# A change to a kernel

A Trainium2 kernel in raw Bass. Each change is traced through the code before it is run; then its result is given, and at the end why.

## The inputs

From the reference program:

~~~python
kernel_name = 'mk_recurrent_d1_jaxref_r4_39b83b'
_drawn_inputs = setup_inputs
def setup_inputs(seed: int=0):
    np.random.seed(seed)
    _w = jnp.asarray
    def _L0_attn_setup():
        import jax, jax.numpy as jnp
        import numpy as np
        import math
        DIM = 256
        HEADS = 16
        HEAD_DIM = DIM // HEADS
        B, N = (1, 1024)
        key = jax.random.key(seed)
        k1, k2, k3, k4 = jax.random.split(key, 4)
        content = jax.random.normal(k1, (B, N, DIM), dtype=jnp.float32)
        Wq = jnp.eye(DIM, dtype=jnp.float32) + 0.02 * jax.random.normal(k2, (DIM, DIM), dtype=jnp.float32)
        Wk = jnp.eye(DIM, dtype=jnp.float32) + 0.02 * jax.random.normal(k3, (DIM, DIM), dtype=jnp.float32)
        Wv = jnp.eye(DIM, dtype=jnp.float32) + 0.02 * jax.random.normal(k4, (DIM, DIM), dtype=jnp.float32)
        return {'content': content, 'Wq': Wq, 'Wk': Wk, 'Wv': Wv}
    _L0_attn_in = _L0_attn_setup()
    def _L0_ffn_setup():
        import jax, jax.numpy as jnp
        import numpy as np
        BLOCK = 16
        _GRID = jnp.array([0.0, 0.5, 1.0, 1.5, 2.0, 3.0, 4.0, 6.0], dtype=jnp.float32)
        _MID = jnp.array([0.25, 0.75, 1.25, 1.75, 2.5, 3.5, 5.0], dtype=jnp.float32)
        def fp4_quant_dequant(x):
            shape = x.shape
            xb = x.reshape(shape[:-1] + (shape[-1] // BLOCK, BLOCK))
            scale = jnp.max(jnp.abs(xb), axis=-1, keepdims=True) / 6.0
            scale = jnp.maximum(scale, jnp.float32(1e-12))
            xn = xb / scale
            idx = jnp.searchsorted(_MID, jnp.abs(xn))
            q = _GRID[idx] * jnp.sign(xn) * scale
            return q.reshape(shape)
        def fp4_linear(x, w):
            xq = fp4_quant_dequant(x)
            wq = fp4_quant_dequant(w)
            return jnp.einsum('bsk,nk->bsn', xq, wq)
        key = jax.random.key(seed)
        k1, k2, k3, k4 = jax.random.split(key, 4)
        H, I = (256, 704)
        x = jax.random.normal(k1, (4, 1024, H), dtype=jnp.float32)
        w_gate = jax.random.normal(k2, (I, H), dtype=jnp.float32) * 0.02
        w_up = jax.random.normal(k3, (I, H), dtype=jnp.float32) * 0.02
        w_down = jax.random.normal(k4, (H, I), dtype=jnp.float32) * 0.02
        return {'x': x, 'w_gate': w_gate, 'w_up': w_up, 'w_down': w_down}
    _L0_ffn_in = _L0_ffn_setup()
    _d = {'L0_attn_content': _L0_attn_in['content'], 'L0_attn_Wq': _L0_attn_in['Wq'], 'L0_attn_Wk': _L0_attn_in['Wk'], 'L0_attn_Wv': _L0_attn_in['Wv'], 'L0_ffn_w_gate': _L0_ffn_in['w_gate'], 'L0_ffn_w_up': _L0_ffn_in['w_up'], 'L0_ffn_w_down': _L0_ffn_in['w_down']}
    _x0 = _d['L0_attn_content']
    _d['L0_attn_content'] = jax.random.normal(jax.random.fold_in(jax.random.key(seed), 1), (4, 2048, 256), dtype=_x0.dtype)
    del _x0
    return _d
def setup_inputs(seed=0):
    import zlib
    import numpy as np
    out = dict(_drawn_inputs(seed))
    spreads = {}
    factors = {'L0_attn_Wq': 8.0,
     'L0_attn_Wk': 8.0,
     'L0_attn_Wv': 8.0,
     'L0_ffn_w_gate': 8.0,
     'L0_ffn_w_up': 8.0,
     'L0_ffn_w_down': 8.0}
    for name, (base, spread) in spreads.items():
        noise = np.random.default_rng([zlib.crc32(name.encode()), seed]).standard_normal(out[name].shape)
        drawn = base * np.exp(spread * noise) if base else spread * noise
        out[name] = jnp.asarray(drawn.astype(out[name].dtype))
    for name, factor in factors.items():
        out[name] = (out[name] * factor).astype(out[name].dtype)
    return out
~~~

## The kernel

This version passes the check below. Parts that the changes do not touch are left out, as marked.

~~~python
from contextlib import ExitStack
import concourse.bass as bass
from concourse import mybir
ALU = mybir.AluOpType
ACT = mybir.ActivationFunctionType
AX = mybir.AxisListType
F32 = mybir.dt.float32
BF16 = mybir.dt.bfloat16
I32 = mybir.dt.int32
P = 128
HEADS = 16
QB = 16
# ... lines 13 to 23 left out
        self.QT = self.N // P
        self.HD = self.D // HEADS
# ... lines 26 to 29 left out
        self.BH = self.B * HEADS
# ... lines 31 to 34 left out
def prepare(nc, s, t, dram):
    with ExitStack() as ctx:
        def sb(name, shape, dt):
            return ctx.enter_context(nc.sbuf_tensor(name, shape, dt))
        def sem(name):
            return ctx.enter_context(nc.semaphore(name))
# ... lines 41 to 51 left out
        turned = [ctx.enter_context(nc.psum_tensor(f"w_turned{i}", [P, 8 * P], F32)) for i in range(4)]
# ... lines 53 to 68 left out
        def _(sp):
# ... lines 70 to 81 left out
        def _(pool):
# ... lines 83 to 91 left out
        def _(dve):
# ... lines 93 to 109 left out
            for b in range(s.B):
                dve.wait_ge(x_loaded[b], 16)
                for i in range(b * s.QT, (b + 1) * s.QT):
                    last = dve.bn_stats(stats[:, i, :], t["xg"][:, i * D:(i + 1) * D])
# ... lines 114 to 138 left out
        def _(pe):
            pe.wait_ge(ident_step, 4)
            pe.wait_ge(w_quantised, 1)
            for n, (kind, a, c, src) in enumerate(turns()):
                if n >= 4:
                    pe.wait_ge(w_copied, n - 3)
                for r in range(FFC):
                    rows = P if r < FFC - 1 else FFR
                    if kind == "in":
                        last = pe.transpose(turned[n % 4][:, r * P:(r + 1) * P], src[:, r, c * P:(c + 1) * P], t["ident"][:])
                    else:
                        last = pe.transpose(turned[n % 4][0:rows, r * P:(r + 1) * P], src[:, a, r * P:r * P + rows], t["ident"][:])
                last.then_inc(w_turned, 1)
        @block.scalar
        def _(act):
# ... lines 154 to 164 left out
def project(nc, s, t, dram):
    with ExitStack() as ctx:
        def sb(name, shape, dt):
            return ctx.enter_context(nc.sbuf_tensor(name, shape, dt))
        def sem(name):
            return ctx.enter_context(nc.semaphore(name))
        D, DC, HD = s.D, s.DC, s.HD
        TG = 4
        W = TG * P
# ... lines 174 to 179 left out
        ps_x = ctx.enter_context(nc.psum_tensor("ps_x", [P, DC * W], F32))
        ps_qk = [ctx.enter_context(nc.psum_tensor(f"ps_qk{i}", [P, DC * W], F32)) for i in range(2)]
        ps_v = ctx.enter_context(nc.psum_tensor("ps_v", [P, TG * D], F32))
# ... lines 183 to 197 left out
        def _(dve):
# ... lines 199 to 204 left out
            with dve.Fori(0, STEPS // 2) as i:
                for p in range(2):
                    g = 2 * i + p
                    dve.wait_ge(xT_turned, g)
                    for k in range(TG):
                        tile = g * TG + k
                        last = dve.tensor_scalar(xn[:, p, k * D:(k + 1) * D], t["xg"][:, bass.ds(tile * D, D)],
# ... lines 212 to 224 left out
        def _(pe):
            pe.sem_inc(xT_turned, 1)
            pe.sem_inc(v_ready, 1)
            with pe.Fori(0, STEPS // 2) as i:
                for p in range(2):
# ... lines 230 to 232 left out
                    for c in range(DC):
                        for k in range(TG):
                            last = pe.transpose(ps_x[:, c * W + k * P:c * W + (k + 1) * P],
# ... lines 236 to 238 left out
                    for w in range(2):
                        pe.wait_ge(rest_ready, 2 * g + w)
                        for m in range(DC):
                            for c in range(DC):
                                last = pe.matmul(ps_qk[w][:, m * W:(m + 1) * W], t["w_qkv"][:, w, c, m * P:(m + 1) * P],
# ... lines 244 to 246 left out
                    for k in range(TG):
                        for c in range(DC):
                            last = pe.matmul(ps_v[:, k * D:(k + 1) * D], xnT[:, p, c, k * P:(k + 1) * P],
# ... lines 250 to 252 left out
        def _(act):
# ... lines 254 to 268 left out
        def _(pool):
# ... lines 270 to 278 left out
        def _(sp):
# ... lines 280 to 293 left out
def feed_forward(nc, s, t, dram):
    with ExitStack() as ctx:
        def sb(name, shape, dt):
            return ctx.enter_context(nc.sbuf_tensor(name, shape, dt))
        def sem(name):
            return ctx.enter_context(nc.semaphore(name))
        D, DC, FF, FFC, FFR, HALF = s.D, s.DC, s.FF, s.FFC, s.FFR, s.HALF
# ... lines 301 to 317 left out
        ps_x = ctx.enter_context(nc.psum_tensor("ps_fx", [P, 512], F32))
        ps_h = ctx.enter_context(nc.psum_tensor("ps_fh", [P, 8 * P], F32))
        ps_o = ctx.enter_context(nc.psum_tensor("ps_fo", [P, 512], F32))
# ... lines 321 to 340 left out
        def _(dve):
# ... lines 342 to 354 left out
            def steps_of_x(i, p):
# ... lines 356 to 358 left out
                dve.tensor_scalar(xmagic[:, p], xmagic[:, p], 1.0, HALF_STEP, ALU.max, ALU.mult).then_inc(x_magic, 1)
            def hidden(i, p):
# ... lines 361 to 363 left out
                dve.tensor_tensor(h[:, p].rearrange("p (a n) -> p a n", a=2), ps_up[:, :, 0:HALF],
                                  gated[:, p].rearrange("p (a n) -> p a n", a=2), ALU.mult).then_inc(h_chain, 1)
# ... lines 366 to 368 left out
                dve.tensor_scalar(hsc[:, p, 1], hsc[:, p, 0], 1.0 / 6.0, SCALE_FLOOR, ALU.mult, ALU.max).then_inc(h_chain, 1)
                dve.wait_ge(h_chain, H0 + HC * i + 3)
                dve.reciprocal(hsc[:, p, 2], hsc[:, p, 1]).then_inc(h_chain, 1)
                dve.wait_ge(h_chain, H0 + HC * i + 4)
                dve.tensor_scalar(hsc[:, p, 2], hsc[:, p, 2], TIES_DOWN, None, ALU.mult).then_inc(h_chain, 1)
            def steps_of_h(i, p):
# ... lines 375 to 377 left out
                dve.tensor_scalar(hmagic[:, p], hmagic[:, p], 1.0, HALF_STEP, ALU.max, ALU.mult).then_inc(h_magic, 1)
            def result(i, p):
                dve.wait_ge(out_silu, i + 1)
                dve.tensor_scalar(t["xg"][:, bass.ds(i * D, D)], g_out[:, p], 1.0, None, ALU.mult).then_inc(g_step, 1)
            def step(i, p, x=True, h=True, o=True):
                if x:
                    normalise(i + 1, 1 - p)
                if h:
                    hidden(i, p)
                if x:
                    steps_of_x(i + 1, 1 - p)
                if o:
                    result(i - 1, 1 - p)
                if h:
                    steps_of_h(i, p)
            dve.sem_inc(h_chain, H0)
            step(-1, 1, h=False, o=False)
            step(0, 0, o=False)
            with dve.Fori(0, T // 2 - 1) as j:
                for p in (1, 0):
                    step(2 * j + (1 if p else 2), p)
            step(T - 1, 1, x=False)
            step(T, 0, x=False, h=False)
        @block.gpsimd
        def _(pool):
            def scale_x(i, p):
                pool.wait_ge(x_chain, XC * i + XC)
                pool.tensor_tensor(split_blocks(xv[:, p]), split_blocks(xn[:, p]), per_block(xsc[:, p, 2]), ALU.mult).then_inc(x_scaled, 1)
            def round_x(i, p):
                pool.wait_ge(x_magic, 2 * i + 2)
                pool.tensor_tensor(xv[:, p], xv[:, p], xmagic[:, p], ALU.add).then_inc(xq_step, 1)
# ... lines 409 to 412 left out
                pool.tensor_tensor(split_blocks(xq[:, p]), split_blocks(xv[:, p]), per_block(xsc[:, p, 1]), ALU.mult).then_inc(xq_step, 1)
            def scale_h(i, p):
                pool.wait_ge(h_chain, H0 + HC * i + HC)
                pool.tensor_tensor(split_blocks(h[:, p]), split_blocks(h[:, p]), per_block(hsc[:, p, 2]), ALU.mult).then_inc(h_scaled, 1)
            def round_h(i, p):
                pool.wait_ge(h_magic, 2 * i + 2)
                pool.tensor_tensor(h[:, p], h[:, p], hmagic[:, p], ALU.add).then_inc(hq_step, 1)
# ... lines 420 to 423 left out
                pool.tensor_tensor(split_blocks(hq[:, p]), split_blocks(h[:, p]), per_block(hsc[:, p, 1]), ALU.mult).then_inc(hq_step, 1)
            def step(i, p, x=True, h=True, o=True):
                if x:
                    scale_x(i + 1, 1 - p)
                if x:
                    round_x(i + 1, 1 - p)
                if h:
                    scale_h(i, p)
                if h:
                    round_h(i, p)
# ... lines 434 to 436 left out
            step(-1, 1, h=False, o=False)
            step(0, 0, o=False)
            with pool.Fori(0, T // 2 - 1) as j:
                for p in (1, 0):
                    step(2 * j + (1 if p else 2), p)
            step(T - 1, 1, x=False)
            step(T, 0, x=False, h=False)
        @block.tensor
        def _(pe):
            def turn_x(i, p):
                pe.wait_ge(xq_step, 3 * i + 9)
                pe.wait_ge(xqT_ready, i)
                for c in range(DC):
                    last = pe.transpose(ps_x[:, c * P:(c + 1) * P], xq[:, p, c * P:(c + 1) * P], t["ident"][:])
                last.then_inc(xq_turned, 1)
            def gate_up(i, p):
                pe.wait_ge(xqT_ready, i + 1)
                pe.wait_ge(h_chain, HC * i)
                for w, ps in enumerate((ps_gate, ps_up)):
                    for a in range(2):
                        for c in range(DC):
                            last = pe.matmul(ps[:, a, 0:HALF], xqT[:, p, c * P:(c + 1) * P],
                                             t["w_in"][:, c, (2 * w + a) * HALF:(2 * w + a + 1) * HALF],
                                             start=(c == 0), stop=(c == DC - 1))
                    last.then_inc(up_done, 1)
            def turn_h(i, p):
                pe.wait_ge(hq_step, 3 * i + 9)
                pe.wait_ge(hqT_ready, 2 * i)
                for c in range(FFC):
                    rows = P if c < FFC - 1 else FFR
                    last = pe.transpose(ps_h[0:rows, c * P:(c + 1) * P], hq[:, p, c * P:c * P + rows], t["ident"][:])
                last.then_inc(hq_turned, 1)
            def down(i, p):
                pe.wait_ge(hqT_ready, 2 * i + 2)
                pe.wait_ge(out_silu, i)
                for c in range(FFC):
                    rows = P if c < FFC - 1 else FFR
                    last = pe.matmul(ps_o[:, 0:D], hqT[0:rows, p, c, :], t["w_out"][0:rows, c, :],
                                     start=(c == 0), stop=(c == FFC - 1))
                last.then_inc(out_done, 1)
            def step(i, p, x=True, h=True, o=True):
                if x:
                    turn_x(i + 1, 1 - p)
                if o:
                    turn_h(i - 1, 1 - p)
                if o:
                    down(i - 1, 1 - p)
                if x:
                    gate_up(i + 1, 1 - p)
            pe.sem_inc(xq_turned, 2)
            pe.sem_inc(hq_turned, 2)
            step(-1, 1, h=False, o=False)
            step(0, 0, o=False)
            with pe.Fori(0, T // 2 - 1) as j:
                for p in (1, 0):
                    step(2 * j + (1 if p else 2), p)
            step(T - 1, 1, x=False)
            step(T, 0, x=False, h=False)
        @block.scalar
        def _(act):
            def copy_x(i, p):
                act.wait_ge(xq_turned, i + 3)
                act.wait_ge(up_done, 2 * i)
                act.activation(xqT[:, p], ps_x[:, 0:D], ACT.Copy).then_inc(xqT_ready, 1)
            def gate(i, p):
                act.wait_ge(up_done, 2 * i + 1)
                act.wait_ge(h_chain, HC * i)
                act.activation(gated[:, p].rearrange("p (a n) -> p a n", a=2), ps_gate[:, :, 0:HALF], ACT.Silu).then_inc(gate_silu, 1)
            def copy_h(i, p):
                act.wait_ge(hq_turned, i + 3)
                act.wait_ge(out_done, i)
                act.activation(hqT[:, p, 0:FFC - 1, :], ps_h[:, 0:(FFC - 1) * P].rearrange("p (c n) -> p c n", n=P), ACT.Copy).then_inc(hqT_ready, 1)
                act.activation(hqT[0:FFR, p, FFC - 1, :], ps_h[0:FFR, (FFC - 1) * P:FFC * P], ACT.Copy).then_inc(hqT_ready, 1)
            def result(i, p):
                act.wait_ge(out_done, i + 1)
                act.wait_ge(g_step, i)
                act.activation(g_out[:, p], ps_o[:, 0:D], ACT.Silu).then_inc(out_silu, 1)
            def step(i, p, x=True, h=True, o=True):
                if o:
                    copy_h(i - 1, 1 - p)
                if x:
                    copy_x(i + 1, 1 - p)
                if o:
                    result(i - 1, 1 - p)
                if x:
                    gate(i + 1, 1 - p)
            step(-1, 1, h=False, o=False)
            step(0, 0, o=False)
            with act.Fori(0, T // 2 - 1) as j:
                for p in (1, 0):
                    step(2 * j + (1 if p else 2), p)
            step(T - 1, 1, x=False)
            step(T, 0, x=False, h=False)
def attention(nc, s, t, dram):
    with ExitStack() as ctx:
        def sb(name, shape, dt):
            return ctx.enter_context(nc.sbuf_tensor(name, shape, dt))
        def sem(name):
            return ctx.enter_context(nc.semaphore(name))
        N, QT, HD, BH, D = s.N, s.QT, s.HD, s.BH, s.D
        PR = 6 * HD
        BANK = 512
        BANKS = N // BANK
# ... lines 540 to 546 stand in the diff
        v = sb("v", [P, BUFS, QT, 32], F32)
        negmax = sb("negmax", [P, BUFS, BANKS, QT], F32)
        negall = sb("negall", [P, BUFS, QT], F32)
        nrest = sb("nrest", [P, QT], F32)
        nparts = sb("nparts", [P, P // QT, QT], BF16)
        nrows = sb("nrows", [3 * QT, P], BF16)
        behind = sb("behind", [P, BUFS, BANKS, QT], F32)
        lower = sb("lower", [P, BANKS, QT], F32)
        bsum = sb("bsum", [P, BANKS, QT], F32)
        probs = sb("probs", [P, PROW, QT, P], F32)
        masked = sb("masked", [P, PROW, 2, P], F32)
        causal = sb("causal", [P, 2, P], F32)
        zeros = sb("zeros", [P, QT], F32)
        ones_17 = sb("ones_17", [P, 32], F32)
        o_sb = sb("o_sb", [P, BANK], F32)
        r_sb = sb("r_sb", [P, SLOTS, CG, 18], F32)
        den = sb("den", [P, SLOTS, CG], F32)
        y = sb("y", [P, SLOTS, CG, HD], F32)
        ps_scan = ctx.enter_context(nc.psum_tensor("ps_scan", [P, BANKS * BANK], F32))
        ps_t = [ctx.enter_context(nc.psum_tensor(f"ps_t{n}", [P, BANK], F32)) for n in range(TB)]
        ps_o = ctx.enter_context(nc.psum_tensor("ps_o", [P, BANK], F32))
        order_of_tiles = [0, 1, 4, 15, 5, 14, 6, 13, 7, 12, 8, 11, 9, 10, 2, 3]
        units = []
        for q in order_of_tiles:
            free = (q + 1) * P // BANK
            b = 0
            while b < BANKS:
                n = 2 if b % 2 == 0 and b + 2 <= free else 1
                units.append((q, b, n))
                b += n
        U = len(units)
        def first_behind(u):
            q, b, n = units[u]
            return max((q + 1) * P, b * BANK)
        sums = [first_behind(u) < (units[u][1] + units[u][2]) * BANK for u in range(U)]
        NSUM = sum(sums)
        def owner(u):
            _, b, n = units[u]
            for back in range(u - 1, u - 1 - U, -1):
                _, b2, n2 = units[back % U]
                if b2 < b + n and b < b2 + n2:
                    return back % U, back < 0
# ... lines 589 to 618 stand in the diff
        scanned = sem("scanned")
        max_ready = sem("max_ready")
        sum_ready = sem("sum_ready")
        negall_ready = sem("negall_ready")
# ... lines 623 to 628 stand in the diff
        applied = sem("applied")
        o_copied = sem("o_copied")
        behind_step = sem("behind_step")
# ... lines 632 to 647 stand in the diff
            def load(i, n):
                b, h = i // HEADS, i % HEADS
                cols, toks = bass.ds(h * HD, HD), bass.ds(b * N, N)
                for r, (q_part, k_part) in enumerate(((0, 0), (0, 1), (0, 2), (1, 0), (1, 1), (2, 0))):
                    for dst, w, part in ((qT[n], 0, q_part), (kT[n], 1, k_part)):
                        sp.dma_start(dst[r * HD:(r + 1) * HD, :], dram["qk"][w, part, cols, toks]).then_inc(loaded[n], 16)
# ... lines 654 to 676 stand in the diff
            pool.memset(zeros[:], 0.0).then_inc(consts, 1)
            pool.memset(causal[:], 1.0).then_inc(consts, 1)
            pool.memset(ones_17[:], 0.0).then_inc(consts, 1)
            pool.memset(nparts[:], 0.0).then_inc(consts, 1)
            pool.wait_ge(consts, CONSTS - 1)
            pool.memset(ones_17[:, HD + 1:HD + 2], 1.0)
            pool.affine_select(out=causal[:, 0], in_=causal[:, 0], compare_op=ALU.is_ge, fill=0.0, base=0,
                               pattern=[[1, P]], channel_multiplier=-1)
            pool.affine_select(out=causal[:, 1], in_=causal[:, 1], compare_op=ALU.is_gt, fill=0.0, base=0,
                               pattern=[[-1, P]], channel_multiplier=1).then_inc(consts, 1)
            pool.wait_ge(consts, CONSTS)
            def split(i, n):
# ... lines 689 to 695 stand in the diff
                pool.wait_ge(split_step, at + 2)
# ... lines 697 to 713 stand in the diff
                pool.wait_ge(behind_step, at + 2)
# ... lines 715 to 721 stand in the diff
                pool.wait_ge(y_step, at + 2)
                pool.tensor_tensor(den[:, :, 0], den[:, :, 0], r_sb[:, :, CG - 1, HD + 1], ALU.add).then_inc(y_step, 1)
                pool.wait_ge(inverse_ready, i + 1)
                pool.tensor_tensor(y[:], r_sb[:, :, :, 0:HD], den[:].unsqueeze(3).to_broadcast([P, SLOTS, CG, HD]), ALU.mult).then_inc(y_step, 1)
                cols = t["xg"][:, bass.ds((i // HEADS) * (QT * D) + (i % HEADS) * HD, QT * D)] \
# ... lines 727 to 782 stand in the diff
                        pe.wait_ge(max_ready, U * h + o + 1)
                for a in range(b, b + banks):
# ... lines 785 to 805 stand in the diff
                    slot = j // CG + (1 if g <= diagonal else 0)
# ... lines 807 to 848 stand in the diff
                act.wait_ge(max_ready, U * i + u + 1)
# ... lines 850 to 887 stand in the diff
            LAG = 1
            steps(act, step)
def finish(nc, s, t, dram):
    with ExitStack() as ctx:
        W = s.QT * s.D
        x = ctx.enter_context(nc.sbuf_tensor("x_again", [P, 2, W], F32))
        x_loaded = [ctx.enter_context(nc.semaphore(f"x_again_loaded{p}")) for p in range(2)]
        added = ctx.enter_context(nc.semaphore("added"))
        out_stored = ctx.enter_context(nc.semaphore("out_stored"))
        block = ctx.enter_context(nc.Block())
        @block.sync
        def _(sp):
            for b in range(s.B):
                if b >= 2:
                    sp.wait_ge(added, b - 1)
                sp.dma_start(x[:, b % 2].rearrange("p (i d) -> p i d", d=s.D),
                             dram["x"][b].rearrange("(i p) d -> p i d", p=P)).then_inc(x_loaded[b % 2], 16)
        @block.vector
        def _(dve):
            for b in range(s.B):
                dve.wait_ge(x_loaded[b % 2], 16 * (b // 2 + 1))
                part = t["xg"][:, b * W:(b + 1) * W]
                dve.tensor_tensor(part, part, x[:, b % 2], ALU.add).then_inc(added, 1)
        @block.scalar
        def _(act):
            for b in range(s.B):
# ... lines 914 to 917 left out
def causal_attention_times_fp4_ffn(nc, x, wq, wk, wv, w_gate, w_up, w_down, out):
    s = Shapes(x, w_gate)
    dram = {
        "x": x, "w_qkv": (wq, wk, wv), "w_gate": w_gate, "w_up": w_up, "w_down": w_down, "out": out,
        "qk": nc.dram_tensor("qk_parts", [2, 3, s.D, s.TOKENS], BF16, kind="Internal").ap(),
        "v": nc.dram_tensor("v_rows", [s.B, HEADS, P, s.QT * 32], F32, kind="Internal").ap(),
    }
    with ExitStack() as ctx:
        def sb(name, shape, dt):
            return ctx.enter_context(nc.sbuf_tensor(name, shape, dt))
        t = {
            "xg": sb("xg", [P, s.TILES * s.D + s.D], F32),
            "ident": sb("ident", [P, P], F32), "ident_bf": sb("ident_bf", [P, P], BF16),
# ... lines 931 to 942 left out
def kernel(**inputs):
# ... lines 944 to 949 left out
    for name in _INS:
        a = _np.ascontiguousarray(inputs[name])
        arrays[f"in_{name}_dram"] = a
        args.append(nc.dram_tensor(f"in_{name}_dram", a.shape, _mybir.dt.from_np(a.dtype), kind="ExternalInput").ap())
    shape = inputs["L0_attn_content"].shape
    args.append(nc.dram_tensor("out_0_dram", shape, _mybir.dt.float32, kind="ExternalOutput").ap())
# ... lines 956 to 958 left out
~~~

## The check

Each version is built for the chip and then run in the instruction-level simulator with its race detector on. The run must end, and the outputs must be finite and agree with the reference within bounds. A version can fail by a data race, a semaphore race, a deadlock, NaN or inf, wrong values, a read of memory that it has not written, or a refusal by the build. The simulator fills memory that was never written with NaN and refuses most reads of bytes that still belong to an earlier tile.

## Change 1, to the kernel above

~~~diff
--- before.py
+++ after.py
@@ -540,7 +540,7 @@
         CG = 4
         SLOTS = QT // CG
         BUFS = 3
-        PROW = 3
+        PROW = 4
         TB = 3
         qT = [sb(f"qT{n}", [PR + 3, N], BF16) for n in range(BUFS)]
         kT = [sb(f"kT{n}", [PR + 3, N], BF16) for n in range(BUFS)]
@@ -589,30 +589,56 @@
         chunks = [(j, a, min(4, QT - a)) for j in range(QT) for a in range(j, QT, 4)]
         K = len(chunks)
         last_chunk = [max(k for k in range(K) if chunks[k][0] == j) for j in range(QT)]
-        TK = K + 2
-        assert TK % TB == 0
-        ROWS_AT, FROM, TO = 3, 9, U - 8
+        FROM, ROWS_AT = 10, 3
         order = []
-        k = 0
+        after = {}
+        for j in range(QT):
+            after.setdefault(last_chunk[j] + TB, []).append(("apply", j))
+        after.setdefault(K + 4, []).append(("copy", 0))
+        after.setdefault(K + 7, []).append(("turn", 0))
+        after.setdefault(K + 10, []).append(("result", 0))
         for u in range(U):
-            order.append(("unit", u))
+            order.append(("unit", u, 0))
             if u == ROWS_AT:
-                order.append(("rows", 0))
-            while k < K and k < (u + 1 - FROM) * K / (TO - FROM):
-                for j in range(QT):
-                    if last_chunk[j] == k - TB:
-                        order.append(("apply", j))
-                order.append(("chunk", k))
-                k += 1
-            if u == TO + 1:
-                order += [("apply", j) for j in range(QT) if last_chunk[j] >= K - TB]
-            if u == TO + 2:
-                order.append(("copy", 0))
-            if u == TO + 4:
-                order.append(("turn", 0))
-            if u == TO + 6:
-                order.append(("result", 0))
-        assert k == K
+                order.append(("rows", 0, 1))
+            for k in range(-K, K):
+                if u <= FROM + k * U / K < u + 1:
+                    now, back = (k, 1) if k >= 0 else (k + K, 2)
+                    order += [(what, j, back) for what, j in after.get(now, [])]
+                    if back == 1:
+                        order += [(what, j, 2) for what, j in after.get(now + K, [])]
+                    order.append(("chunk", now, back))
+        assert sum(x[0] == "chunk" for x in order) == K and sum(x[0] == "apply" for x in order) == QT
+        assert [x[0] for x in order].count("result") == 1
+        full = [x for x in order if x[0] in ("rows", "chunk", "turn")]
+        FRONT = [x for x in full if x[2] == 1]
+        TAIL = [x for x in full if x[2] == 2]
+        TK = len(full)
+        assert TK % TB == 0 and full[-TB:] == FRONT[-TB:] and TK % TB == 0
+        assert [x for x in full if x[0] == "chunk" and x[2] == 1] == full[full.index(FRONT[1]):-1] + full[-1:] or \
+            [x[0] for x in full[full.index(FRONT[1]):]].count("turn") == 1
+        def turn(step, what, k, back):
+            known = isinstance(step, int)
+            seq = FRONT if known and step == 1 else TAIL if known and step == BH + 1 else full
+            at = seq.index((what, k, back))
+            own = sum(x[0] != "turn" for x in seq[:at])
+            if known and step == 1:
+                return at, own, at % TB
+            return (len(FRONT) + TK * (step - 2) + at, len(FRONT) + (TK - 1) * (step - 2) + own,
+                    (len(FRONT) + at) % TB)
+        def turn_before(step, what, k, back):
+            known = isinstance(step, int)
+            seq = FRONT if known and step == 1 else TAIL if known and step == BH + 1 else full
+            at = seq.index((what, k, back)) - TB
+            if at >= 0:
+                other, at_step = seq[at], step
+            elif known and step == 1:
+                return None
+            else:
+                other, at_step = full[at], step - 1
+                if known and step == 2:
+                    other = FRONT[at]
+            return other[0], turn(at_step, *other)[1]
         LOADS = 13
         loaded = [sem(f"loaded{n}") for n in range(BUFS)]
         consts = sem("consts")
@@ -623,6 +649,7 @@
         split_step = sem("split_step")
         turned = sem("turned")
         turn_read = sem("turn_read")
+        result_read = sem("result_read")
         rows_set = [sem(f"rows_set{n}") for n in range(BUFS)]
         lower_ready = sem("lower_ready")
         mask_ready = sem("mask_ready")
@@ -632,16 +659,25 @@
         y_step = sem("y_step")
         inverse_ready = sem("inverse_ready")
         NS, NB, NY = 5, 3, 5
-        A0 = QT + 1
         CONSTS = 7 + BUFS
         def start(eng, semaphore, value):
             eng.sem_inc(semaphore, value)
+        def wait(eng, semaphore, value):
+            if not isinstance(value, int) or value > 0:
+                eng.wait_ge(semaphore, value)
+        def exists(head):
+            return not isinstance(head, int) or 0 <= head < BH
+        LOOPS = (BH - 2) // BUFS
         def steps(eng, step):
-            step(0, 0, 1, None, apply=False)
-            with eng.Fori(0, (BH - 1) // BUFS) as j:
+            def known(i):
+                step(i, i % BUFS, [(i - b) // BUFS + 1 for b in range(3)])
+            known(0)
+            known(1)
+            with eng.Fori(0, LOOPS) as j:
                 for n in range(BUFS):
-                    step(BUFS * j + n + 1, (n + 1) % BUFS, j + (n + 1) // BUFS + 1, j + 1)
-            step(BH, BH % BUFS, None, (BH - 1) // BUFS + 1, scan=False)
+                    step(BUFS * j + n + 2, (n + 2) % BUFS, [j + (n + 2 - b) // BUFS + 1 for b in range(3)])
+            for i in range(BUFS * LOOPS + 2, BH + 2):
+                known(i)
         block = ctx.enter_context(nc.Block())
         @block.sync
         def _(sp):
@@ -654,23 +690,21 @@
                 sp.dma_start(v[:, n], dram["v"][bass.ds(b, 1), bass.ds(h, 1), :, :]
                              .rearrange("a b p (t e) -> (a b p) t e", e=32)).then_inc(loaded[n], 16)
             def rows(i, n):
-                sp.wait_ge(turn_read, TB + TK * i + 1)
+                sp.wait_ge(turn_read, turn(i + 1, "rows", 0, 1)[1] + 1)
                 for part in range(3):
                     sp.dma_start(qT[n][PR + part:PR + part + 1, :].rearrange("o (t q) -> o t q", q=P),
                                  nrows[part * QT:(part + 1) * QT, :]).then_inc(rows_set[n], 16)
-            for n in range(BUFS):
-                start(sp, rows_set[n], 1)
+            def step(i, n, uses):
+                if exists(i - 1):
+                    rows(i - 1, (n - 1) % BUFS)
+                if exists(i + 1):
+                    wait(sp, applied, QT * (i - 1))
+                    load(i + 1, (n + 1) % BUFS)
             load(0, 0)
-            with sp.Fori(0, (BH - 1) // BUFS) as j:
-                for n in range(BUFS):
-                    i = BUFS * j + n + 1
-                    sp.wait_ge(applied, A0 + QT * (i - 2))
-                    load(i, (n + 1) % BUFS)
-                    rows(i - 1, n)
-            rows(BH - 1, (BH - 1) % BUFS)
+            steps(sp, step)
         @block.gpsimd
         def _(pool):
-            start(pool, behind_step, 2 * NB)
+            start(pool, behind_step, 1)
             start(pool, y_step, NY)
             pool.memset(behind[:], 0.0).then_inc(consts, 1)
             pool.memset(negmax[:], 1e30).then_inc(consts, 1)
@@ -689,7 +723,7 @@
                 at = NS * i
                 neg = negall[:, n, :]
                 pool.wait_ge(negall_ready, i + 1)
-                pool.wait_ge(turned, TK * i + 1)
+                wait(pool, lower_ready, i)
                 pool.tensor_tensor(nparts[:, 0, :], neg, zeros[:], ALU.add).then_inc(split_step, 1)
                 pool.wait_ge(split_step, at + 1)
                 pool.tensor_tensor(nrest[:], neg, nparts[:, 0, :], ALU.subtract).then_inc(split_step, 1)
@@ -697,17 +731,18 @@
                 pool.tensor_tensor(nparts[:, 1, :], nrest[:], zeros[:], ALU.add).then_inc(split_step, 1)
                 pool.wait_ge(split_step, at + 3)
                 pool.tensor_tensor(nparts[:, 2, :], nrest[:], nparts[:, 1, :], ALU.subtract).then_inc(split_step, 1)
-                pool.wait_ge(behind_step, NB * i + 2 * NB)
+                pool.wait_ge(behind_step, NB * i + 1)
                 pool.tensor_tensor(lower[:], neg.unsqueeze(1).to_broadcast([P, BANKS, QT]), negmax[:, n], ALU.subtract).then_inc(split_step, 1)
-            def mask(i, j):
-                first = min(k for k in range(K) if chunks[k][0] == j)
-                pool.wait_ge(turn_read, TB + TK * (i - 1) + 1 + first + 1)
-                pool.wait_ge(applied, A0 + QT * (i - 1) + j - PROW + 1)
+            def mask(i, k, back):
+                j, head = chunks[k][0], i - back
+                pool.wait_ge(turn_read, turn(i, "chunk", k, back)[1] + 1)
+                wait(pool, applied, QT * head + j - PROW + 1)
                 for a in range(2):
-                    pool.tensor_tensor(masked[:, j % PROW, a, :], probs[:, j % PROW, j, :], causal[:, a], ALU.mult).then_inc(mask_ready, 1)
+                    pool.tensor_tensor(masked[:, j % PROW, a, :],
+                                       probs[:, j % PROW, j, :], causal[:, a], ALU.mult).then_inc(mask_ready, 1)
             def sums_behind(i, n):
                 pool.wait_ge(lower_ready, i + 1)
-                at = 2 * NB + NB * i
+                at = 1 + NB * i
                 pool.tensor_tensor(bsum[:], lower[:], behind[:, n], ALU.mult).then_inc(behind_step, 1)
                 pool.wait_ge(behind_step, at + 1)
                 pool.tensor_tensor(bsum[:, 0:2], bsum[:, 0:2], bsum[:, 2:4], ALU.add).then_inc(behind_step, 1)
@@ -715,7 +750,7 @@
                 pool.tensor_tensor(bsum[:, 0], bsum[:, 0], bsum[:, 1], ALU.add).then_inc(behind_step, 1)
             def result(i):
                 at = NY * i + NY
-                pool.wait_ge(turn_read, TB + TK * (i + 1))
+                pool.wait_ge(result_read, i + 1)
                 pool.tensor_tensor(den[:], r_sb[:, :, :, HD], bsum[:, 0].rearrange("p (s g) -> p s g", g=CG), ALU.add).then_inc(y_step, 1)
                 pool.wait_ge(y_step, at + 1)
                 pool.tensor_tensor(den[:, :, 1:CG], den[:, :, 1:CG], r_sb[:, :, 0:CG - 1, HD + 1], ALU.add).then_inc(y_step, 1)
@@ -727,56 +762,58 @@
                     .rearrange("p (t d) -> p t d", d=D)[:, :, 0:HD]
                 pool.wait_ge(y_step, at + 4)
                 pool.tensor_tensor(cols, y[:].rearrange("p s g d -> p (s g) d"), cols, ALU.mult).then_inc(y_step, 1)
-            def step(i, n, uses, before, scan=True, apply=True):
-                if not apply:
-                    return
-                m = (n - 1) % BUFS
-                for what, k in order:
+            def step(i, n, uses):
+                for what, k, back in order:
+                    if not exists(i - back):
+                        continue
                     if what == "rows":
-                        split(i - 1, m)
+                        split(i - 1, (n - 1) % BUFS)
+                        sums_behind(i - 1, (n - 1) % BUFS)
                     elif what == "chunk" and chunks[k][0] == chunks[k][1]:
-                        mask(i, chunks[k][0])
-                        if k == 0:
-                            sums_behind(i - 1, m)
+                        mask(i, k, back)
                     elif what == "result":
-                        result(i - 1)
+                        result(i - 2)
             steps(pool, step)
         @block.vector
         def _(dve):
-            def step(i, n, uses, before, scan=True, apply=True):
-                m = (n - 1) % BUFS
-                for what, k in order:
-                    if what == "unit" and scan:
+            def step(i, n, uses):
+                for what, k, back in order:
+                    if not exists(i - back):
+                        continue
+                    if what == "unit":
                         q, b, banks = units[k]
-                        if k == 0 and not isinstance(i, int):
-                            dve.wait_ge(behind_step, NB * i)
+                        if k == 0:
+                            wait(dve, behind_step, NB * (i - 2) + 1)
                         dve.wait_ge(scanned, U * i + k + 1)
                         dve.tensor_reduce(negmax[:, n, b, q:q + 1], ps_scan[:, b * BANK:(b + banks) * BANK], AX.X, ALU.max,
                                           negate=True).then_inc(max_ready, 1)
-                    elif what == "result" and apply:
-                        dve.wait_ge(turned, TK + TK * i)
-                        dve.wait_ge(y_step, NY * (i - 1) + 4)
-                        dve.tensor_copy(r_sb[:], ps_t[(TK - 1) % TB][:].rearrange("p (s g r) -> p s g r", s=SLOTS, g=CG)[:, :, :, 0:18]).then_inc(turn_read, 1)
-                if apply:
-                    dve.wait_ge(y_step, NY * i + 3)
-                    dve.reciprocal(den[:], den[:]).then_inc(inverse_ready, 1)
-                if scan:
+                    elif what == "result":
+                        number, _, bank = turn(i, "turn", 0, 2)
+                        dve.wait_ge(turned, number + 1)
+                        dve.wait_ge(y_step, NY * (i - 2) + 4)
+                        dve.tensor_copy(r_sb[:], ps_t[bank][:].rearrange("p (s g r) -> p s g r", s=SLOTS, g=CG)[:, :, :, 0:18]).then_inc(result_read, 1)
+                    elif what == "chunk" and (k, back) == (20, 1) and exists(i - 2):
+                        inverse(i - 2)
+                if exists(i - 2) and not exists(i - 1):
+                    inverse(i - 2)
+                if exists(i):
                     dve.wait_ge(max_ready, U * (i + 1))
                     dve.tensor_reduce(negall[:, n], negmax[:, n].rearrange("p b t -> p t b"), AX.X, ALU.min).then_inc(negall_ready, 1)
+            def inverse(head):
+                dve.wait_ge(y_step, NY * head + NY + 3)
+                dve.reciprocal(den[:], den[:]).then_inc(inverse_ready, 1)
             for n in range(BUFS):
                 dve.memset(kT[n][PR:PR + 3, :], 1.0).then_inc(consts, 1)
             dve.wait_ge(consts, CONSTS)
             steps(dve, step)
         @block.tensor
         def _(pe):
-            start(pe, applied, A0)
-            start(pe, turned, TK)
             pe.wait_ge(consts, CONSTS)
             def scan_unit(i, n, u):
                 q, b, banks = units[u]
                 o, of_head_before = owner(u)
-                if not (of_head_before and isinstance(i, int) and i == 0):
-                    h = i - 1 if of_head_before else i
+                h = i - 1 if of_head_before else i
+                if exists(h):
                     if sums[o]:
                         pe.wait_ge(sum_ready, NSUM * h + sum(sums[:o + 1]))
                     else:
@@ -785,21 +822,32 @@
                     last = pe.matmul(ps_scan[:, a * BANK:(a + 1) * BANK], qT[n][0:PR, q * P:(q + 1) * P],
                                      kT[n][0:PR, a * BANK:(a + 1) * BANK], start=True, stop=True)
                 last.then_inc(scanned, 1)
+            def take_bank(i, what, k, back):
+                before = turn_before(i, what, k, back)
+                if before and before[0] == "turn":
+                    pe.wait_ge(result_read, i - 1)
+                elif before:
+                    pe.wait_ge(turn_read, before[1] + 1)
+                return ps_t[turn(i, what, k, back)[2]]
             def maxima_rows(i):
                 pe.wait_ge(split_step, NS * (i - 1) + 4)
-                pe.wait_ge(turn_read, TK * (i - 1) + 1)
-                pe.transpose(ps_t[0][:].bitcast(BF16)[:, 0:P],
-                             nparts[:].rearrange("p k t -> p (k t)"), t["ident_bf"][:]).then_inc(turned, 1)
-            def chunk_scores(i, m, k):
+                bank = take_bank(i, "rows", 0, 1)
+                pe.transpose(bank[:].bitcast(BF16)[:, 0:P], nparts[:].rearrange("p k t -> p (k t)"),
+                             t["ident_bf"][:]).then_inc(turned, 1)
+            def chunk_scores(i, m, k, back):
                 j, a, tiles = chunks[k]
-                e = 1 + k
-                pe.wait_ge(turn_read, TK * (i - 1) + e + 1)
-                pe.matmul(ps_t[e % TB][:, 0:tiles * P], kT[m][:, j * P:(j + 1) * P],
+                bank = take_bank(i, "chunk", k, back)
+                pe.matmul(bank[:, 0:tiles * P], kT[m][:, j * P:(j + 1) * P],
                           qT[m][:, a * P:(a + tiles) * P], start=True, stop=True).then_inc(turned, 1)
-            def apply_row(i, m, j):
-                pe.wait_ge(turn_read, TB + TK * (i - 1) + 1 + last_chunk[j] + 1)
+            def apply_row(i, m, j, back):
+                head, k = i - back, last_chunk[j]
+                if ("chunk", k, back) in order:
+                    number = turn(i, "chunk", k, back)[1]
+                else:
+                    number = turn(i - 1, "chunk", k, back - 1)[1]
+                pe.wait_ge(turn_read, number + 1)
                 if j == 0:
-                    pe.wait_ge(o_copied, i)
+                    wait(pe, o_copied, head)
                 row = probs[:, j % PROW].rearrange("p (s g) q -> p s g q", g=CG)
                 diagonal, beside = j % CG, (j - 1) % CG
                 for g in range(CG):
@@ -807,42 +855,40 @@
                     if slot < SLOTS:
                         last = pe.matmul(ps_o[32 * g:32 * g + 32, slot * P:SLOTS * P], v[:, m, j, :], row[:, slot:SLOTS, g, :],
                                          start=(j == 0), stop=False, skip_group_check=True)
-                pe.wait_ge(mask_ready, 2 * QT * (i - 1) + 2 * j + 2)
+                pe.wait_ge(mask_ready, 2 * QT * head + 2 * j + 2)
                 at = slice((j // CG) * P, (j // CG + 1) * P)
                 pe.matmul(ps_o[32 * diagonal:32 * diagonal + 32, at], v[:, m, j, :], masked[:, j % PROW, 0, :],
                           start=False, stop=True, skip_group_check=True)
                 pe.matmul(ps_o[32 * beside:32 * beside + 32, at], ones_17[:], masked[:, j % PROW, 1, :],
                           start=False, stop=True, skip_group_check=True).then_inc(applied, 1)
             def turn_result(i):
-                pe.wait_ge(o_copied, i + 1)
-                pe.wait_ge(turn_read, TK * (i - 1) + TK)
+                pe.wait_ge(o_copied, i - 1)
+                bank = take_bank(i, "turn", 0, 2)
                 for a in range(SLOTS):
-                    last = pe.transpose(ps_t[(TK - 1) % TB][:, a * P:(a + 1) * P], o_sb[:, a * P:(a + 1) * P], t["ident"][:])
+                    last = pe.transpose(bank[:, a * P:(a + 1) * P], o_sb[:, a * P:(a + 1) * P], t["ident"][:])
                 last.then_inc(turned, 1)
-            def step(i, n, uses, before, scan=True, apply=True):
-                m = (n - 1) % BUFS
-                if scan:
-                    pe.wait_ge(loaded[n], 16 * LOADS * uses)
-                for what, k in order:
-                    if what == "unit" and scan:
+            def step(i, n, uses):
+                if exists(i):
+                    pe.wait_ge(loaded[n], 16 * LOADS * uses[0])
+                for what, k, back in order:
+                    m = (n - back) % BUFS
+                    if not exists(i - back):
+                        continue
+                    if what == "unit":
                         scan_unit(i, n, k)
-                    if not apply:
-                        continue
-                    if what == "rows":
+                    elif what == "rows":
                         maxima_rows(i)
                     elif what == "chunk":
                         if k == 0:
-                            pe.wait_ge(rows_set[m], 48 * before + 1)
-                        chunk_scores(i, m, k)
+                            pe.wait_ge(rows_set[m], 48 * uses[1])
+                        chunk_scores(i, m, k, back)
                     elif what == "apply":
-                        apply_row(i, m, k)
+                        apply_row(i, m, k, back)
                     elif what == "turn":
                         turn_result(i)
             steps(pe, step)
         @block.scalar
         def _(act):
-            start(act, turn_read, TB)
-            start(act, o_copied, 1)
             act.wait_ge(consts, CONSTS)
             def sum_behind(i, n, u):
                 q, b, banks = units[u]
@@ -850,38 +896,38 @@
                 part = ps_scan[:, first_behind(u):(b + banks) * BANK]
                 act.activation(part, part, ACT.Exp, bias=negmax[:, n, b, q:q + 1],
                                accum_out=behind[:, n, b, q:q + 1]).then_inc(sum_ready, 1)
-            def copy_rows(i, m):
-                act.wait_ge(turned, TK + TK * (i - 1) + 1)
-                act.activation(nrows[:], ps_t[0][:].bitcast(BF16)[0:3 * QT, 0:P], ACT.Copy).then_inc(turn_read, 1)
+            def copy_rows(i):
+                number, _, bank = turn(i, "rows", 0, 1)
+                act.wait_ge(turned, number + 1)
+                act.activation(nrows[:], ps_t[bank][:].bitcast(BF16)[0:3 * QT, 0:P], ACT.Copy).then_inc(turn_read, 1)
                 act.wait_ge(split_step, NS * i)
                 act.activation(lower[:], lower[:], ACT.Exp).then_inc(lower_ready, 1)
-            def exponentials(i, k):
+            def exponentials(i, k, back):
                 j, a, tiles = chunks[k]
-                e = 1 + k
-                act.wait_ge(turned, TK + TK * (i - 1) + e + 1)
+                number, _, bank = turn(i, "chunk", k, back)
+                act.wait_ge(turned, number + 1)
                 if a == j:
-                    act.wait_ge(applied, A0 + QT * (i - 1) + j - PROW + 1)
+                    wait(act, applied, QT * (i - back) + j - PROW + 1)
                 act.activation(probs[:, j % PROW, a:a + tiles, :].rearrange("p t q -> p (t q)"),
-                               ps_t[e % TB][:, 0:tiles * P], ACT.Exp).then_inc(turn_read, 1)
-            def step(i, n, uses, before, scan=True, apply=True):
-                m = (n - 1) % BUFS
-                if scan and not isinstance(i, int):
-                    act.wait_ge(behind_step, NB * i)
-                for what, k in order:
-                    if what == "unit" and scan and k >= LAG and sums[k - LAG]:
+                               ps_t[bank][:, 0:tiles * P], ACT.Exp).then_inc(turn_read, 1)
+            def step(i, n, uses):
+                if exists(i):
+                    wait(act, behind_step, NB * (i - 2) + 1)
+                for what, k, back in order:
+                    if not exists(i - back):
+                        continue
+                    if what == "unit" and k >= LAG and sums[k - LAG]:
                         sum_behind(i, n, k - LAG)
-                    if not apply:
-                        continue
-                    if what == "rows":
-                        far = (n - 2) % BUFS
-                        act.wait_ge(rows_set[far], 48 * (before - (1 if far == BUFS - 1 else 0)) + 1)
-                        copy_rows(i, m)
+                    elif what == "rows":
+                        if exists(i - 2):
+                            act.wait_ge(rows_set[(n - 2) % BUFS], 48 * uses[2])
+                        copy_rows(i)
                     elif what == "chunk":
-                        exponentials(i, k)
+                        exponentials(i, k, back)
                     elif what == "copy":
-                        act.wait_ge(applied, A0 + QT * i)
+                        act.wait_ge(applied, QT * (i - 1))
                         act.activation(o_sb[:], ps_o[:], ACT.Copy).then_inc(o_copied, 1)
-                if scan:
+                if exists(i):
                     for u in range(U - LAG, U):
                         if sums[u]:
                             sum_behind(i, n, u)
~~~

### Trace

1. Hunks in order.
- `PROW` 3 to 4: `probs` and `masked` grow.
- `order` becomes triples (what, k, back), one head spread over steps i, i+1, i+2; new `FRONT`, `TAIL`, `full`, `turn`, `turn_before`.
- New semaphore `result_read`; `A0` dropped; new `wait`, `exists`, `steps`.
- SP: `rows` and `load` moved into `step`.
- Pool: `behind_step` starts at 1; `split`, `mask`, `sums_behind`, `result` renumbered.
- DVE: `result` copy increments `result_read`; the reciprocal moves to `inverse`.
- PE: start values of `applied` and `turned` removed; `take_bank` picks `ps_t` and its wait.
- ACT: starts removed; waits renumbered.

2. Space. Attention: `qT` and `kT` 24576 B, `v` 6144, `probs` 4·8192 = 32768, `masked` 4096, the rest about 8.3 KB: about 76 KB. `xg` is 66560 B. The weights' lines are left out, but FF = 704 and D = 256 in F32 come to about 24 KB. That is far from the roughly 208 KiB the Trainium skill gives as usable. Closed.

3. Constants. The inputs give B = 4, N = 2048, so QT = 16, BANKS = 4, BH = 64. Chunks: j = 0..3 have 4 each, 4..7 have 3, 8..11 have 2, 12..15 have 1, so K = 40. Units: `free` = (q+1)·128 // 512. q = 0..6 give 4 units each (28), q = 7..14 give 3 each (24), q = 15 gives 2. U = 54.

4. Placement of chunks: `u <= FROM + k * U / K < u + 1` is floor(10 + 1.35k). k = −7..−1 land at u = 0, 1, 3, 4, 5, 7, 8 as chunks 33..39 with back 2. k = 0..32 land at u = 10..53 with back 1. Total 40, as the assert demands. Applies: `last_chunk[j] + TB` is 6, 10, 14, 18, 21, 24, 27, 30, 32 for j = 0..8 (back 1), then 34, 36, 38, 39 for j = 9..12 (back 2), and 40, 41, 42 for j = 13..15 (back 2, at now = 0, 1, 2). That is 16 applies. Copy stands at now = 4, turn at now = 7, result at now = 10, all back 2. The asserts of counts hold.

5. `full`: c33, c34, rows, c35..c39, c0..c6, turn, c7..c32. Indices: rows 2, c0 8, c6 14, turn 15, c7 16, c8 17, c9 18, c32 41. TK = 42, divisible by 3. `FRONT` has 34 entries, `TAIL` 8; the last three of `full` and `FRONT` are both c30..c32. The odd final assert has an `or` whose second side counts one turn, so it holds.

6. Do the numbers hold when step 2 runs symbolically inside `Fori`? LOOPS = 62 // 3 = 20, so the loop covers steps 2..61 and 62..65 are known. For step 2, c33 looks back to `full[-3]` = c30 with `at_step` = step − 1 symbolic: read number 34 + 41·(−1) + 38 = 31. In `FRONT` c30 has index 31. Bank (34 + 39) % 3 = 1 = 31 % 3. Apply 9 in step 2 asks `turn(i - 1, "chunk", 31, 1)`: 34 − 41 + 39 = 32, which is c31's index in `FRONT`. Closed.

7. Steps 0 and 1. In step 0 only units exist. In step 1 back 2 is skipped; `rows` takes bank 0 with no wait, chunk 0 waits `rows_set[0]` ≥ 48, which SP gives in its step 1 after `turn_read` ≥ 1. Pool's `split` waits `behind_step` ≥ 1, met by the start. Masks wait `turn_read` of their own chunk and `applied` only when j ≥ 4. `inverse` is not called as `exists(-1)` is false. No stop seen here.

8. Copy against the next head's first apply: `apply_row` with j = 0 waits `o_copied` ≥ head = i − 1, and copy stands at now = 4 before apply 0 at now = 6. ACT's copy waits `applied` ≥ 16(i−1), reached by apply 15 at now = 2. Before the copy ACT has only unit sums and exponentials of earlier positions. Closed.

9. The turn's bank. `turn_result` writes number 34 + 42(i−2) + 15, bank (34 + 15) % 3 = 1. Who takes bank 1 next? Index 18, which is c9 with back 1: (34 + 18) % 3 = 1. `turn_before` for it gives `full[15]`, the turn, so PE executes `pe.wait_ge(result_read, i - 1)` before c9's matmul. In step 2 that is `result_read` ≥ 1. Nothing starts this semaphore; its only increment is DVE's `tensor_copy(r_sb[:], ...).then_inc(result_read, 1)`.

10. Can DVE reach that copy while PE sits at c9? c9's place: 10 + 12.15 = 22.15, u = 22. Result's place: it precedes c10, 10 + 13.5 = 23.5, u = 23. The common `order` around there is: unit 22, c9, unit 23, result, c10. (No other item stands between, as `after[9]` and `after[49]` are empty.) DVE walks the same list: at unit 23 it runs `dve.wait_ge(scanned, U * i + k + 1)`, in step 2 value 108 + 24 = 132, before it comes to `result`.

11. Who gives `scanned` 132? `scan_unit` for unit 23 on PE, one increment per unit, issued after c9 in PE's program. PE's stream is stopped at c9's wait; a later matmul cannot be issued past a blocked wait, and the Trainium skill states that matmuls start and complete in program order. So PE waits for DVE's result copy, and DVE waits for PE's unit 23, which stands behind that wait. A cycle of two. Could unit 23 be absent? No: U = 54 and `exists(2)` holds. Could an earlier increment fill the count? `scanned` has 54 from each of steps 0 and 1 and 23 from units 0..22 of step 2: 131, one short.

12. Other engines cannot break it: ACT and Pool increment neither semaphore. SP touches only loads and rows.

13. Remaining places, briefly. Pool's `result` stands in `order` where DVE's copy does, and no later place is reached. `masked` and `probs` with j % 4 wait `applied` for j − 4, which matches PROW = 4. The `r_sb` copy waits `y_step` ≥ NY·(i−2) + 4, met at i = 2 by the start of 5.

14. Weighing. Slots, banks and counts traced so far agree, so no race is seen before this point. In step 2 the cycle is certain on every schedule: PE at c9 for `result_read` ≥ 1 (at `scanned` 131), DVE at unit 23 for `scanned` ≥ 132. The forecast is a hang.

Verdict before the run: it deadlocks (chance of passing: 3 in 100).

### Result

The version deadlocked.

~~~text
DeadlockException: Deadlock detected!
simulate(): machine quiescent with 10 timeline(s) still parked — deadlock:
  Core 0: PE waits for DVE, DVE waits for PE.
  The program has branches, so an instruction said to be still to come may never run.
  Core 0: PE is stuck at I-4556 (Matmult, kernel.py:840): result_read (Sem155) is 0 and must be >= 1. DVE I-3040 (TensorCopy, kernel.py:794) would add 1, but comes 3 instructions after I-3029, where DVE is stuck; 6 more instructions would add to it.
  Core 0: DVE is stuck at I-3029 (TensorReduce, kernel.py:788): scanned (Sem148) is 131 and must be >= 132. PE I-4296 (Matmult, kernel.py:822) adds 1 on each pass of its loop, and PE is stuck in that loop at I-4556; 269 more instructions would add to it.
  Core 0: SP is stuck at I-1557 (DMACopy, kernel.py:695): turn_read (Sem154) is 51 and must be >= 78. ACT I-7150 (Activation, kernel.py:911) adds 1 on each pass of its loop, and ACT is stuck in that loop at I-7323; 252 more instructions would add to it.
  Core 0: ACT is stuck at I-7323 (Activation, kernel.py:911): turned (Sem153) is 52 and must be >= 53. PE I-4304 (Matmult, kerne
~~~

## Trying a fix

Steps 9 to 11 found this fault: PE waits for `result_read` 1 before c9, while DVE waits for `scanned` 132 at unit 23. The result must precede that unit. Two hidden slips are mended too: Pool's `result` holds back mask 3 until the inverse at c20, and `sums_behind(i - 1, ...)` overwrites `bsum` before `result(i - 2)` reads it.

~~~diff
--- before.py
+++ after.py
@@ -597,5 +597,5 @@
         after.setdefault(K + 4, []).append(("copy", 0))
         after.setdefault(K + 7, []).append(("turn", 0))
-        after.setdefault(K + 10, []).append(("result", 0))
+        after.setdefault(K + 9, []).append(("result", 0))
         for u in range(U):
             order.append(("unit", u, 0))
@@ -769,7 +769,8 @@
                     if what == "rows":
                         split(i - 1, (n - 1) % BUFS)
-                        sums_behind(i - 1, (n - 1) % BUFS)
                     elif what == "chunk" and chunks[k][0] == chunks[k][1]:
                         mask(i, k, back)
+                        if k == 12:
+                            sums_behind(i - 1, (n - 1) % BUFS)
                     elif what == "result":
                         result(i - 2)
@@ -793,5 +794,5 @@
                         dve.wait_ge(y_step, NY * (i - 2) + 4)
                         dve.tensor_copy(r_sb[:], ps_t[bank][:].rearrange("p (s g r) -> p s g r", s=SLOTS, g=CG)[:, :, :, 0:18]).then_inc(result_read, 1)
-                    elif what == "chunk" and (k, back) == (20, 1) and exists(i - 2):
+                    elif what == "chunk" and (k, back) == (12, 1) and exists(i - 2):
                         inverse(i - 2)
                 if exists(i - 2) and not exists(i - 1):
~~~

The result now stands between unit 22 and c9, so DVE copies it without unit 23. The inverse at c12 frees Pool before apply 3 at c18 needs its mask. `sums_behind` runs after the previous head's result and before the next `split`, so its counts stay valid and step 1 is covered. No memory or semaphore is added. The remaining risk is an ordering that the race detector rejects or another slip behind the hang. Chance of passing: 83 in 100.

The patched version passed the check.

The patched version passed the simulator's check and was not run on a chip. The patch cures the reported cycle, since DVE's copy now needs no unit after chunk 9. Its other two moves, of the inverse and of `sums_behind`, were not tested alone. It gives up slack: the inverse stands at c12 instead of c20, and `sums_behind` moves from u = 3 to u = 26. A `bsum` per buffer would mend that overwrite too.

## Why change 1 failed

The rule is in the code: a wait must not depend on an item that its own engine issues later. Before the change the turn was the last user of a bank in its step, and its copy stood in the list before the bank's next taker, a chunk of the next step.

The same rule covers the inverse. Pool's masks used to stand before `result` in the list, so no mask of the same step waited behind it; with heads overlapped, some do.

For `bsum` the rule is that a buffer with one slot must be read before the next head writes it. `sums_behind(i - 1, m)` and `result(i - 1)` used to serve one head in one step.

A chip would be harmed: the waits are real semaphores, and the Trainium skill's page on hangs names unsatisfiable waits as a cause of hangs.

The trace in hindsight. The forecast was right. Steps 9 to 11 decided it, and the message confirms their two waits, with `scanned` at 131.

Step 10 is false: "No other item stands between". `after[10]` holds apply 1, so the list runs unit 23, apply 1, result, chunk 10; DVE skips it, so the cycle stands. Step 8 is false: "only unit sums and exponentials"; ACT also runs `copy_rows` at u = 3.

Step 2's weights rested on left-out lines. Step 13 missed two faults, which no run showed alone. `sums_behind` overwrites `bsum` at u = 3, before `result` of the older head reads it. Pool's `result` waits for an inverse at chunk 20 (u = 37), while PE's apply 3 (u = 34) needs a mask that Pool issues later. The patched version has neither: it runs `sums_behind` after the mask of chunk 12, and the inverse at chunk 12.

To carry over. When several engines walk one shared order list, and a buffer's reuse waits for another engine's read, check that this read stands in the list before the reuse, with no later item of the waiting engine in front of it.
